# A change to a kernel

A Trainium2 kernel in Tile for eight cores. Each change is traced through the code before it is run; then its result is given, and at the end why.

## The inputs

From the reference program:

~~~python
kernel_name = 'mk_seq_preln_d1_jaxref_r8_dd3721'
_drawn_inputs = setup_float32
def setup_float32(seed: int=0):
    np.random.seed(seed)
    _w = jnp.asarray
    def _L0_attn_setup():
        import jax, jax.numpy as jnp
        import numpy as np
        B, L, D_IN, D_OUT, H, WIN = (1, 256, 128, 128, 16, 64)
        D_H = D_OUT // H
        key = jax.random.key(0)
        ks = jax.random.split(key, 5)
        s = 0.02
        return {'x': jax.random.normal(ks[0], (B, L, D_IN), dtype=jnp.float32), 'Wq': jax.random.normal(ks[1], (D_IN, D_OUT), dtype=jnp.float32) * s, 'Wk': jax.random.normal(ks[2], (D_IN, D_OUT), dtype=jnp.float32) * s, 'Wv': jax.random.normal(ks[3], (D_IN, D_OUT), dtype=jnp.float32) * s, 'Wo': jax.random.normal(ks[4], (D_OUT, D_IN), dtype=jnp.float32) * s}
    _L0_attn_in = _L0_attn_setup()
    def _L0_ffn_setup():
        import jax, jax.numpy as jnp
        import numpy as np
        TOP_K = 2
        CAPACITY_FACTOR = 1.0
        key = jax.random.key(0)
        ks = jax.random.split(key, 4)
        sl, bs, hs, ffn, E = (256, 8, 128, 512, 8)
        x = jax.random.normal(ks[0], (sl, bs, hs), dtype=jnp.float32)
        w_router = jax.random.normal(ks[1], (hs, E), dtype=jnp.float32) * 0.02
        w1 = jax.random.normal(ks[2], (E, hs, ffn), dtype=jnp.float32) * 0.02
        w2 = jax.random.normal(ks[3], (E, ffn, hs), dtype=jnp.float32) * 0.02
        bias = jnp.zeros((1, 1, hs), dtype=jnp.float32)
        return {'x': x, 'w_router': w_router, 'w1': w1, 'w2': w2, 'bias': bias}
    _L0_ffn_in = _L0_ffn_setup()
    _d = {'L0_attn_x': _L0_attn_in['x'], 'L0_attn_Wq': _L0_attn_in['Wq'], 'L0_attn_Wk': _L0_attn_in['Wk'], 'L0_attn_Wv': _L0_attn_in['Wv'], 'L0_attn_Wo': _L0_attn_in['Wo'], 'L0_ffn_w_router': _L0_ffn_in['w_router'], 'L0_ffn_w1': _L0_ffn_in['w1'], 'L0_ffn_w2': _L0_ffn_in['w2'], 'L0_ffn_bias': _L0_ffn_in['bias']}
    _x0 = _d['L0_attn_x']
    _d['L0_attn_x'] = jax.random.normal(jax.random.fold_in(jax.random.key(0), 1), (8, 1024, 128), dtype=_x0.dtype)
    del _x0
    return _d
def setup_float32(seed=0):
    import zlib
    import numpy as np
    out = dict(_drawn_inputs(seed))
    spreads = {'L0_ffn_bias': (0.0, 0.1)}
    factors = {'L0_attn_Wq': 8.0,
     'L0_attn_Wk': 8.0,
     'L0_attn_Wv': 8.0,
     'L0_attn_Wo': 7.971,
     'L0_ffn_w_router': 5.303,
     'L0_ffn_w1': 4.756,
     'L0_ffn_w2': 4.689}
    for name, (base, spread) in spreads.items():
        noise = np.random.default_rng([zlib.crc32(name.encode()), seed]).standard_normal(out[name].shape)
        drawn = base * np.exp(spread * noise) if base else spread * noise
        out[name] = jnp.asarray(drawn.astype(out[name].dtype))
    for name, factor in factors.items():
        out[name] = (out[name] * factor).astype(out[name].dtype)
    return out
def setup_inputs():
    return {k: jnp.asarray(v).astype(jnp.bfloat16) for k, v in setup_float32(0).items()}
~~~

## The kernel

This version passes the check below.

~~~python
import ml_dtypes
import numpy as np
import concourse.bass as bass
from concourse import mybir
F32 = mybir.dt.float32
BF16 = mybir.dt.bfloat16
F16 = mybir.dt.float16
ALU = mybir.AluOpType
AF = mybir.ActivationFunctionType
AX = mybir.AxisListType
CORES = ("core_a", "core_b", "hbm")
SSCALE = 2.0**-16
def input_shard_spec():
    return {"L0_attn_x": (CORES, None, None)}
def _consts():
    p = np.arange(128)
    s = p // 32
    i = p % 32
    ident = np.eye(128)
    selT = (i[:, None] == i[None, :]).astype(np.float32)
    c = np.arange(96)
    age = c[None, :] - i[:, None]
    tri = np.where((age >= 0) & (age < 64), 0.0, -30000.0)
    tri4 = np.tile(tri, (1, 4))
    hm = np.repeat(((p // 8) % 4)[:, None] == np.arange(4)[None, :], 32, axis=1)
    vm = np.repeat(s[:, None] == np.arange(4)[None, :], 8, axis=1)
    ca = np.concatenate([ident, selT, tri4, hm, vm], 1).astype(np.float16)
    iota = np.tile((1000 + np.arange(64))[None, :], (128, 1))
    lstrict = (p[:, None] < p[None, :]).astype(np.float32)
    cb = np.concatenate([lstrict, iota], 1).astype(np.float16)
    tb = np.tile(-1e-6 * np.arange(8), (128, 2))
    cf = tb.astype(np.float32)
    sones = (((np.arange(32) // 8)[None, :] == s[:, None]) * SSCALE).astype(ml_dtypes.bfloat16)
    lt = np.repeat((np.arange(8)[None, :] < np.arange(8)[:, None]), 8, axis=1)
    return ca, cb, cf, sones, lt.astype(np.float32)
def kernel(tc, ins, outs):
    nc = tc.nc
    x, out = ins["L0_attn_x"], outs[0]
    pid = nc.sync.partition_id()
    ca_d, cb_d, cf_d, so_d, lt_d = [nc.inline_tensor(a, name=f"cst{k}") for k, a in enumerate(_consts())]
    Q = range(4)
    with (
        tc.tile_pool(name="w", bufs=1) as wp,
        tc.tile_pool(name="act", bufs=1) as ap,
        tc.tile_pool(name="tmp", bufs=2) as tp,
        tc.tile_pool(name="psb", bufs=2, space=bass.MemoryType.PSUM) as pb,
        tc.tile_pool(name="psa", bufs=2, space=bass.MemoryType.PSUM) as pa,
        tc.tile_pool(name="pss", bufs=2, space=bass.MemoryType.PSUM) as pss,
    ):
        big = lambda: pb.tile([128, 2, 512], F32, name="big")
        accb = lambda: pa.tile([128, 512], F32, name="accb")
        sm = lambda: pss.tile([128, 512], F32, name="sm")
        sm16 = lambda: pss.tile([128, 1024], F16, name="sm16", tag="sm")
        xv = x[0].rearrange("(q p c) d -> p q c d", q=4, c=2)
        xs = [ap.tile([128, 2, 128], BF16, name=f"xs{q}") for q in Q]
        ca = wp.tile([128, 800], F16, name="ca")
        cf = wp.tile([128, 16], F32, name="cf")
        cb = wp.tile([128, 192], F16, name="cb")
        sones = wp.tile([128, 32], BF16, name="sones")
        wqkv = [wp.tile([128, 128], BF16, name=f"wqkv{k}") for k in range(4)]
        wr = wp.tile([128, 8], BF16, name="wr")
        bias = wp.tile([128, 128], BF16, name="bias")
        lt = wp.tile([128, 64], F32, name="lt")
        w1 = wp.tile([128, 8, 512], BF16, name="w1")
        w2 = wp.tile([128, 8, 4, 128], BF16, name="w2")
        nc.sync.dma_start(out=xs[0][:], in_=xv[:, 0])
        nc.scalar.dma_start(out=ca[:, 0:128], in_=ca_d[:, 0:128])
        nc.sync.dma_start(out=xs[1][:], in_=xv[:, 1])
        nc.scalar.dma_start(out=wqkv[0][:], in_=ins["L0_attn_Wq"][:, :])
        nc.sync.dma_start(out=wqkv[1][:], in_=ins["L0_attn_Wk"][:, :])
        nc.scalar.preload_act_table_set("natural_log_exp_and_others")
        nc.sync.dma_start(out=wqkv[2][:], in_=ins["L0_attn_Wv"][:, :])
        nc.sync.dma_start(out=ca[:, 128:800], in_=ca_d[:, 128:800])
        nc.sync.dma_start(out=xs[2][:], in_=xv[:, 2])
        nc.sync.dma_start(out=xs[3][:], in_=xv[:, 3])
        nc.sync.dma_start(out=sones[:], in_=so_d[:, :])
        nc.sync.dma_start(out=wqkv[3][:], in_=ins["L0_attn_Wo"][:, :])
        nc.sync.dma_start(out=wr[:], in_=ins["L0_ffn_w_router"][:, :])
        nc.sync.dma_start(out=cf[:], in_=cf_d[:, :])
        nc.sync.dma_start(out=cb[:], in_=cb_d[:, :])
        nc.sync.dma_start(out=bias[:], in_=ins["L0_ffn_bias"][0].broadcast_to([128, 128]))
        nc.sync.dma_start(out=lt[:], in_=lt_d[bass.ds(pid, 1), :].broadcast_to([128, 64]))
        for e2 in range(2):
            es = slice(4 * e2, 4 * e2 + 4)
            nc.sync.dma_start(out=w1[:, es], in_=ins["L0_ffn_w1"][es].rearrange("e h f -> h e f"))
        for e2 in range(2):
            es = slice(4 * e2, 4 * e2 + 4)
            nc.sync.dma_start(out=w2[:, es], in_=ins["L0_ffn_w2"][es].rearrange("e (f c) h -> f e c h", c=4))
        ident, selT, tri4 = ca[:, 0:128], ca[:, 128:256], ca[:, 256:640]
        hm = ca[:, 640:768].rearrange("p (s i) -> p s i", s=4)
        vm = ca[:, 768:800].rearrange("p (s d) -> p s d", s=4)
        lstrict, iota = cb[:, 0:128], cb[:, 128:192]
        ones = wp.tile([128, 128], F16, name="ones")
        mhalf = wp.tile([128, 2], F32, name="mhalf")
        nc.gpsimd.memset(mhalf[:], -0.5)
        eps = wp.tile([128, 1], F32, name="eps")
        nc.vector.memset(eps[:], 1e-5)
        nc.vector.memset(ones[:], 1.0)
        def bn(src):
            st = tp.tile([128, 2, 6], F32, name="st", bufs=4)
            mv = tp.tile([128, 2, 2], F32, name="mv", bufs=8)
            for c in range(2):
                nc.vector.bn_stats(out=st[:, c], in_=src[:, c])
            for c in range(2):
                nc.vector.bn_aggr(out=mv[:, c], in_=st[:, c])
            return mv
        def rstd_act(mv):
            r = tp.tile([128, 2], F32, name="rstd", bufs=8)
            nc.scalar.activation(r[:], mv[:, :, 1], AF.Ln, bias=eps[:])
            nc.scalar.activation(r[:], r[:], AF.Exp, scale=-0.5)
            return r
        def rstd_pool(mv):
            r = tp.tile([128, 2], F32, name="rstd", bufs=8)
            nc.gpsimd.tensor_scalar(out=r[:], in0=mv[:, :, 1], scalar1=1e-5, scalar2=None, op0=ALU.add)
            nc.gpsimd.tensor_tensor(out=r[:], in0=r[:], in1=mhalf[:], op=ALU.pow)
            return r
        def normalize(src, dst, mv, r):
            for c in range(2):
                nc.vector.tensor_scalar(
                    out=dst[:, c], in0=src[:, c], scalar1=mv[:, c, 0:1], scalar2=r[:, c : c + 1],
                    op0=ALU.subtract, op1=ALU.mult,
                )
        qT = [ap.tile([128, 320], F16, name=f"qT{q}") for q in Q]
        kx = [ap.tile([128, 8, 4, 32], F16, name=f"kx{q}") for q in Q]
        vx = [ap.tile([128, 8, 4, 4, 8], F16, name=f"vx{q}") for q in Q]
        kT = [ap.tile([128, 256], F16, name=f"kT{q}") for q in Q]
        vc = [ap.tile([128, 8, 4, 8], F16, name=f"vc{q}") for q in Q]
        xnT = [ap.tile([128, 256], F16, name=f"xnT{q}") for q in Q]
        nc.gpsimd.memset(qT[3][:, 256:320], 0.0)
        S = {}
        zr = wp.tile([128, 512], F16, name="zr")
        nc.vector.memset(zr[:], 0.0)
        wu = big()
        for k in range(7):
            nc.tensor.matmul(wu[:, 0], zr[:, 0:128], zr[:], start=True, stop=True)
        def h_bn(q):
            S["mv", q] = bn(xs[q])
        def h_rs(q):
            S["r", q] = rstd_act(S["mv", q])
        def h_norm(q):
            xn = tp.tile([128, 2, 128], F16, name="xn", bufs=3)
            normalize(xs[q], xn, S["mv", q], S["r", q])
            S["xn", q] = xn
        def h_T(q):
            ps = sm16()
            for c in range(2):
                nc.tensor.transpose(ps[:, c * 128 : (c + 1) * 128], S["xn", q][:, c], ident)
            S["hps", q] = ps
        def h_xt(q):
            nc.vector.tensor_copy(
                out=xnT[q][:].rearrange("p (t c) -> p c t", c=2),
                in_=S["hps", q][:, 0:256].rearrange("p (c t) -> p c t", c=2),
            )
        def h_qk(q):
            ps = sm()
            S["qk", q] = ps
            nc.tensor.matmul(ps[:, 0:256], wqkv[0][:], xnT[q][:], start=True, stop=True)
            nc.tensor.matmul(ps[:, 256:512], wqkv[1][:], xnT[q][:], start=True, stop=True)
        def h_cp(q):
            ps = S["qk", q]
            nc.scalar.copy(kT[q][:], ps[:, 256:512])
            nc.scalar.copy(qT[q][:, 0:256], ps[:, 0:256])
            if q:
                nc.gpsimd.tensor_copy(out=qT[q - 1][:, 256:320], in_=qT[q][:, 0:64])
        def h_kx(q, lo=0, n=8):
            sh = [128, n, 4, 32]
            nc.vector.tensor_tensor(
                out=kx[q][:, lo : lo + n],
                in0=kT[q][:].rearrange("p (b i) -> p b i", i=32)[:, lo : lo + n].unsqueeze(2).broadcast_to(sh),
                in1=hm.unsqueeze(1).broadcast_to(sh), op=ALU.mult,
            )
        def h_v(q):
            ps = sm()
            for b in range(8):
                for s in range(4):
                    nc.tensor.matmul(
                        ps[32 * s : 32 * s + 32, 32 * b : 32 * b + 32], xnT[q][:, 32 * b : 32 * b + 32],
                        wqkv[2][:].rearrange("p (g s d) -> p g s d", g=4, s=4)[:, :, s], start=True, stop=True,
                    )
            S["v", q] = ps
        def h_vc(q, dve=False):
            ps = S["v", q]
            if dve:
                nc.vector.tensor_copy(out=vc[q][:].rearrange("p b g d -> p (b g d)"), in_=ps[:, 0:256])
            else:
                nc.scalar.copy(vc[q][:].rearrange("p b g d -> p (b g d)"), ps[:, 0:256])
        def h_vx(q):
            sh = [128, 32, 4, 8]
            nc.vector.tensor_tensor(
                out=vx[q][:].rearrange("p b g s d -> p (b g) s d"),
                in0=vc[q][:].rearrange("p b g d -> p (b g) d").unsqueeze(2).broadcast_to(sh),
                in1=vm.unsqueeze(1).broadcast_to(sh), op=ALU.mult,
            )
        acc = [None] * 4
        first = [0] * 4
        tri2 = tri4.rearrange("p (j k c) -> p j k c", j=4, k=3)[:, :, 0:3:2]
        quads = [slice(32 * g, 32 * g + 32) for g in range(4)]
        def sc(G, gp):
            q, u = divmod(G, 2)
            ps = big()
            S["sc", G, gp] = ps
            for gg in range(2):
                r = quads[2 * gp + gg]
                nc.tensor.matmul(
                    ps[:, gg, 0:384].rearrange("p (j k c) -> p j k c", j=4, k=3)[:, :, 0:3:2],
                    selT[r], tri2[r], start=True, stop=False, skip_group_check=True,
                )
            for j in range(4):
                b = 4 * u + j
                for gg in range(2):
                    r = quads[2 * gp + gg]
                    nc.tensor.matmul(
                        ps[:, gg, j * 96 : (j + 1) * 96], kx[q][r, b].rearrange("p s i -> p (s i)"),
                        qT[q][r, b * 32 : b * 32 + 96], start=False, stop=True, skip_group_check=True,
                    )
        def ex_(G, gp):
            P = tp.tile([128, 2, 384], BF16, name="P", bufs=6)
            nc.scalar.activation(P[:], S["sc", G, gp][:, :, 0:384], AF.Exp, scale=8.0**-0.5)
            S["P", G, gp] = P
        def pv(G):
            q, u = divmod(G, 2)
            Ps = [S["P", G, 0], S["P", G, 1]]
            if G == 0:
                acc[0] = accb()
            if u == 1 and q < 3:
                acc[q + 1] = accb()
            for j in range(4):
                b = 4 * u + j
                gb = 8 * q + b
                for qq in (q, q + 1):
                    lo, hi = max(32 * gb, 256 * qq), min(32 * gb + 96, 256 * qq + 256)
                    if lo >= hi or qq > 3:
                        continue
                    for k in range(2):
                        for g in range(4):
                            lhsT = vx[q][:, b, g].rearrange("p s d -> p (s d)") if k == 0 else sones[:]
                            oo = k * 256 - 256 * qq
                            nc.tensor.matmul(
                                acc[qq][quads[g], lo + oo : hi + oo], lhsT,
                                Ps[g // 2][:, g % 2, j * 96 + lo - 32 * gb : j * 96 + hi - 32 * gb],
                                start=(first[qq] < 4), stop=False, skip_group_check=True,
                            )
                            first[qq] += 1
        def warm(q, n):
            for k in range(n):
                nc.tensor.matmul(acc[q][:], zr[:, 0:128], zr[:], start=False, stop=False, skip_group_check=True)
        x2 = [ap.tile([128, 2, 128], F32, name=f"x2{q}") for q in Q]
        xf = [ap.tile([128, 2, 128], F16, name=f"xf{q}") for q in Q]
        sel = ap.tile([128, 4, 2, 8], F16, name="sel")
        lg = ap.tile([128, 4, 2, 8], F32, name="lg")
        m8 = ap.tile([128, 4, 2, 8], F32, name="m8")
        OH = [ap.tile([128, 2, 8, 64], F16, name=f"OH{q}") for q in Q]
        def p_ls(q):
            ls = tp.tile([128, 256], F32, name="ls")
            S["ls", q] = ls
            nc.scalar.activation(ls[:], acc[q][:, 256:512], AF.Ln)
            nc.scalar.activation(ls[:], ls[:], AF.Exp, scale=-1.0)
        def p_ctx(q):
            ls = S["ls", q]
            ctx = ap.tile([128, 256], F16, name=f"ctx{q}")
            nc.vector.scalar_tensor_tensor(
                out=ctx[:], in0=acc[q][:, 0:256], scalar=SSCALE, in1=ls[:], op0=ALU.mult, op1=ALU.mult
            )
            S["ctx", q] = ctx
        def p_wo(q):
            ps = sm()
            S["pps", q] = ps
            for c in range(2):
                nc.tensor.matmul(
                    ps[:, c * 128 : c * 128 + 128], S["ctx", q][:].rearrange("p (t c) -> p c t", c=2)[:, c], wqkv[3][:],
                    start=True, stop=True,
                )
        def p_res(q):
            ps = S["pps", q]
            nc.vector.tensor_tensor(
                out=x2[q][:], in0=ps[:, 0:256].rearrange("p (c d) -> p c d", c=2), in1=xs[q][:], op=ALU.add
            )
            S["mv2", q] = bn(x2[q])
            S["r2", q] = rstd_pool(S["mv2", q])
        def p_norm(q):
            normalize(x2[q], xf[q], S["mv2", q], S["r2", q])
            nc.gpsimd.tensor_tensor(
                out=x2[q][:], in0=x2[q][:], in1=bias[:].unsqueeze(1).broadcast_to([128, 2, 128]), op=ALU.add
            )
        def p_T(q):
            xt_ps = S["pps", q][:, 256:384].bitcast(F16)
            for c in range(2):
                nc.tensor.transpose(xt_ps[:, c * 128 : (c + 1) * 128], xf[q][:, c], ident)
        def p_xf(q):
            ps = S["pps", q]
            xfT = tp.tile([128, 256], F16, name="xfT")
            S["xfT", q] = xfT
            nc.vector.tensor_copy(out=xfT[:], in_=ps[:, 256:384].bitcast(F16))
        def p_lg(q):
            ps = S["pps", q]
            xfT = S["xfT", q]
            for c in range(2):
                nc.tensor.matmul(
                    ps[:, 384 + c * 8 : 392 + c * 8], xfT[:, c * 128 : (c + 1) * 128], wr[:], start=True, stop=True
                )
        def p_rt(q):
            ps = S["pps", q]
            nc.vector.tensor_tensor(
                out=lg[:, q], in0=ps[:, 384:400].rearrange("p (c e) -> p c e", c=2),
                in1=cf[:].rearrange("p (c e) -> p c e", c=2), op=ALU.add,
            )
            for c in range(2):
                nc.vector.max(out=m8[:, q, c], in_=lg[:, q, c])
            nc.vector.tensor_tensor(
                out=sel[:, q], in0=lg[:, q], in1=m8[:, q, :, 1:2].broadcast_to([128, 2, 8]), op=ALU.is_ge
            )
        def p_rk(q):
            ps = S["pps", q]
            nc.tensor.matmul(
                ps[:, 448:464], lstrict, sel[:, q].rearrange("p c e -> p (c e)"), start=True, stop=True
            )
        def p_qv(q):
            ps = S["pps", q]
            qv = tp.tile([128, 16, 2], F16, name="qv", bufs=4)
            S["qv", q] = qv
            nc.vector.scalar_tensor_tensor(
                out=qv[:], in0=sel[:, q].rearrange("p c e -> p (c e)").unsqueeze(2).broadcast_to([128, 16, 2]), scalar=1000.0, in1=ps[:, 448:464].unsqueeze(2).broadcast_to([128, 16, 2]),
                op0=ALU.mult, op1=ALU.add,
            )
        def p_oh(q, eng=None):
            qv = S["qv", q]
            (eng or nc.vector).tensor_tensor(
                out=OH[q][:].rearrange("p c e (j k) -> p (c e) j k", k=2), in0=qv[:].unsqueeze(2).broadcast_to([128, 16, 32, 2]),
                in1=iota.rearrange("p (j k) -> p j k", k=2).unsqueeze(1).broadcast_to([128, 16, 32, 2]), op=ALU.is_equal,
            )
        W16 = ap.tile([128, 64, 2], F16, name="W16")
        ct = ap.tile([128, 8], F32, name="ct")
        cts = ap.tile([128, 8, 8], F32, name="cts")
        rks = ap.tile([128, 64], F32, name="rks")
        ex = ap.tile([128, 8, 8], F32, name="rex")
        def r_cnt():
            cps = sm()
            S["cps"] = cps
            nc.tensor.matmul(cps[:, 0:64], ones[:], sel[:].rearrange("p q c e -> p (q c e)"), start=True, stop=True)
        def r_send(cc, recv):
            cps = S["cps"]
            nc.vector.tensor_reduce(
                out=ct[:], in_=cps[:, 0:64].rearrange("p (a e) -> p e a", e=8), axis=AX.X, op=ALU.add
            )
            S["inc"] = cc.remote_dma_broadcast_einops(cts[:], ct[:], remote_sem=recv, repeat="R p f -> S p R f")
        def r_rank():
            sh = [128, 4, 2, 8]
            rps = sm()
            rv = rps[:, 0:64].rearrange("p (q c e) -> p q c e", q=4, c=2)
            for c in range(2):
                nc.tensor.matmul(
                    rv, lstrict, sel[:, :, c : c + 1].broadcast_to(sh), start=(c == 0), stop=False, skip_group_check=True
                )
            nc.tensor.matmul(rv[:, :, 1], ident, sel[:, :, 0], start=False, stop=False, skip_group_check=True)
            for q in range(3):
                for c in range(2):
                    nc.tensor.matmul(
                        rps[:, 16 * (q + 1) : 64], ones[:],
                        sel[:, q, c : c + 1].broadcast_to([128, 2 * (3 - q), 8]),
                        start=False, stop=False, skip_group_check=True,
                    )
            nc.vector.tensor_copy(out=rks[:], in_=rps[:, 0:64])
        def r_soft():
            l3 = lg[:].rearrange("p q c e -> p (q c) e")
            m3 = m8[:].rearrange("p q c e -> p (q c) e")
            d = tp.tile([128, 8, 8], F32, name="rd")
            nc.vector.tensor_tensor(out=d[:], in0=l3, in1=m3[:, :, 0:1].broadcast_to([128, 8, 8]), op=ALU.subtract)
            t = tp.tile([128, 8, 8], F32, name="rt")
            tanh = nc.scalar.activation(t[:], d[:], AF.Tanh, scale=0.5)
            nc.vector.tensor_scalar(out=d[:], in0=t[:], scalar1=-1.0, scalar2=1.0, op0=ALU.mult, op1=ALU.add)
            nc.vector.reciprocal(out=d[:], in_=d[:])
            nc.vector.scalar_tensor_tensor(out=ex[:], in0=t[:], scalar=1.0, in1=d[:], op0=ALU.add, op1=ALU.mult)
            se = tp.tile([128, 8], F32, name="se")
            nc.vector.tensor_reduce(out=se[:], in_=ex[:], axis=AX.X, op=ALU.add)
            nc.vector.reciprocal(out=se[:], in_=se[:])
            s3 = sel[:].rearrange("p q c e -> p (q c) e")
            nc.vector.tensor_tensor(out=ex[:], in0=ex[:], in1=se[:].unsqueeze(2).broadcast_to([128, 8, 8]), op=ALU.mult)
            nc.vector.tensor_tensor(out=ex[:], in0=ex[:], in1=s3, op=ALU.mult)
        def r_valid(cc, recv):
            cc.wait_inc(recv, S["inc"], acquire=[cts[:]])
            cm = tp.tile([128, 8, 8], F32, name="cm")
            nc.vector.tensor_tensor(out=cm[:], in0=cts[:], in1=lt[:].rearrange("p (a b) -> p a b", a=8), op=ALU.mult)
            base = tp.tile([128, 8], F32, name="base")
            nc.vector.tensor_reduce(out=base[:], in_=cm[:].rearrange("p r e -> p e r"), axis=AX.X, op=ALU.add)
            rk = tp.tile([128, 8, 8], F32, name="rk")
            nc.vector.tensor_tensor(
                out=rk[:], in0=rks[:].rearrange("p (a e) -> p a e", e=8),
                in1=base[:].unsqueeze(1).broadcast_to([128, 8, 8]), op=ALU.add,
            )
            nc.vector.scalar_tensor_tensor(
                out=W16[:], in0=rk[:].rearrange("p a e -> p (a e)").unsqueeze(2).broadcast_to([128, 64, 2]), scalar=2047.5,
                in1=ex[:].rearrange("p a e -> p (a e)").unsqueeze(2).broadcast_to([128, 64, 2]), op0=ALU.is_lt, op1=ALU.mult,
            )
        mine = [ap.tile([128, 256], BF16, name=f"mine{q}") for q in Q]
        every = [ap.tile([128, 8, 256], BF16, name=f"every{q}") for q in Q]
        def f_gather(q):
            xg = tp.tile([128, 8, 2, 64], F16, name="xg")
            S["xg", q] = xg
            ps = big()
            S["gps", q] = ps
            for c in range(2):
                nc.tensor.matmul(
                    ps[:, c], xf[q][:, c], OH[q][:, c].rearrange("p e j -> p (e j)"), start=True, stop=True
                )
        def f_xg(q):
            ps, xg = S["gps", q], S["xg", q]
            nc.scalar.copy(xg[:].rearrange("p e c j -> p c e j"), ps[:].rearrange("p c (e j) -> p c e j", e=8))
        def f_up(q, e2):
            ps = big()
            for ee in range(2):
                e = 2 * e2 + ee
                for f in range(4):
                    nc.tensor.matmul(
                        ps[:, ee, f * 128 : f * 128 + 128], w1[:, e].rearrange("p (f c) -> p c f", c=4)[:, f],
                        S["xg", q][:, e].rearrange("p c j -> p (c j)"), start=True, stop=True,
                    )
            h = tp.tile([128, 2, 4, 128], BF16, name="hT", bufs=12)
            nc.scalar.activation(h[:].rearrange("p a f s -> p a (f s)"), ps[:], AF.Gelu_apprx_tanh)
            S["h", q, e2] = h
        def f_ow(q):
            ow = tp.tile([128, 2, 8, 64], F16, name="ow")
            S["ow", q] = ow
            nc.vector.tensor_tensor(
                out=ow[:].rearrange("p c e (j k) -> p (c e) j k", k=2),
                in0=OH[q][:].rearrange("p c e (j k) -> p (c e) j k", k=2),
                in1=W16[:, 16 * q : 16 * q + 16].unsqueeze(2).broadcast_to([128, 16, 32, 2]), op=ALU.mult,
            )
        def f_oht(q):
            tps = sm16()
            S["tps", q] = tps
            for e in range(8):
                for c in range(2):
                    nc.tensor.transpose(
                        tps[64 * c : 64 * c + 64, 128 * e : 128 * e + 128], S["ow", q][:, c, e], ident
                    )
        def f_ohc(q):
            OHT = tp.tile([128, 8, 128], F16, name="OHT")
            nc.vector.tensor_copy(out=OHT[:].rearrange("p e t -> p (e t)"), in_=S["tps", q][:])
            S["OHT", q] = OHT
        def f_down(q, e2):
            if e2 % 2 == 0:
                S["y", q, e2 // 2] = accb()
            yv = S["y", q, e2 // 2][:].rearrange("p (e d) -> p e d", e=4)
            for ee in range(2):
                e = 2 * e2 + ee
                for f in range(4):
                    nc.tensor.matmul(
                        yv[:, e % 4], S["h", q, e2][:, ee, f], w2[:, e, f], start=(f == 0), stop=(f == 3)
                    )
        def f_ys(q, e4):
            if e4 == 0:
                S["ys", q] = tp.tile([128, 8, 128], F16, name="ys", bufs=3)
            nc.vector.tensor_copy(
                out=S["ys", q][:, 4 * e4 : 4 * e4 + 4], in_=S["y", q, e4][:].rearrange("p (e d) -> p e d", e=4)
            )
        def f_comb(q):
            ops = big()
            S["ops", q] = ops
            for e in range(8):
                for c in range(2):
                    nc.tensor.matmul(
                        ops[:, c, 0:128], S["OHT", q][64 * c : 64 * c + 64, e], S["ys", q][64 * c : 64 * c + 64, e],
                        start=(e == 0), stop=(e == 7),
                    )
        def f_out(q):
            ops = S["ops", q]
            nc.vector.tensor_tensor(
                out=mine[q][:].rearrange("p (c d) -> p c d", c=2), in0=ops[:, :, 0:128], in1=x2[q][:], op=ALU.add
            )
        def ship(q, cc, sem):
            inc = cc.remote_dma_broadcast_einops(every[q][:], mine[q][:], remote_sem=sem, repeat="R p f -> S p R f")
            cc.wait_inc(sem, inc, acquire=[every[q][:]])
            nc.sync.dma_start(
                out=out[:, 256 * q : 256 * q + 256, :].rearrange("r (p c) d -> p r (c d)", c=2), in_=every[q][:]
            )
        ET = mybir.EngineType
        with tc.collective(
            replica_groups=[list(range(8))], shared_outs=[cts[:]] + [e[:] for e in every], sems=5
        ) as cc, tc.manual_schedule(engines={ET.PE, ET.Activation, ET.DVE}):
            h_bn(0)
            h_bn(1)
            h_rs(0)
            h_rs(1)
            h_norm(0)
            h_T(0)
            h_xt(0)
            h_qk(0)
            h_norm(1)
            h_T(1)
            h_v(0)
            h_cp(0)
            h_vc(0)
            h_xt(1)
            h_qk(1)
            h_kx(0, 0, 4)
            h_cp(1)
            sc(0, 0)
            sc(0, 1)
            ex_(0, 0)
            h_kx(0, 4, 4)
            h_bn(2)
            h_bn(3)
            h_v(1)
            ex_(0, 1)
            h_vx(0)
            h_kx(1)
            h_rs(2)
            h_rs(3)
            h_vc(1)
            sc(1, 0)
            sc(1, 1)
            ex_(1, 0)
            ex_(1, 1)
            h_norm(2)
            h_T(2)
            h_norm(3)
            pv(0)
            h_xt(2)
            h_vx(1)
            h_T(3)
            sc(2, 0)
            h_qk(2)
            h_cp(2)
            sc(2, 1)
            ex_(2, 0)
            ex_(2, 1)
            h_xt(3)
            h_kx(2)
            pv(1)
            h_qk(3)
            h_v(2)
            sc(3, 0)
            warm(1, 1)
            sc(3, 1)
            h_cp(3)
            h_vc(2, True)
            ex_(3, 0)
            ex_(3, 1)
            h_vx(2)
            h_kx(3)
            pv(2)
            h_v(3)
            h_vc(3, True)
            sc(4, 0)
            p_ls(0)
            p_ctx(0)
            ex_(4, 0)
            sc(4, 1)
            ex_(4, 1)
            h_vx(3)
            pv(3)
            p_wo(0)
            p_res(0)
            sc(5, 0)
            warm(2, 1)
            p_ls(1)
            p_ctx(1)
            ex_(5, 0)
            sc(5, 1)
            ex_(5, 1)
            pv(4)
            p_wo(1)
            p_norm(0)
            p_T(0)
            p_xf(0)
            p_res(1)
            sc(6, 0)
            p_lg(0)
            p_rt(0)
            sc(6, 1)
            ex_(6, 0)
            ex_(6, 1)
            pv(5)
            p_rk(0)
            p_norm(1)
            p_qv(0)
            sc(7, 0)
            p_T(1)
            p_ls(2)
            p_oh(0)
            p_ctx(2)
            ex_(7, 0)
            sc(7, 1)
            ex_(7, 1)
            p_wo(2)
            pv(6)
            p_xf(1)
            p_res(2)
            p_lg(1)
            p_rt(1)
            f_gather(0)
            f_xg(0)
            pv(7)
            p_rk(1)
            p_ls(3)
            nc.scalar.preload_act_table_set("gelu_apprx_tanh_and_others")
            p_norm(2)
            p_ctx(3)
            p_qv(1)
            f_up(0, 0)
            p_T(2)
            p_wo(3)
            p_oh(1)
            p_xf(2)
            p_res(3)
            p_lg(2)
            f_gather(1)
            p_rt(2)
            p_rk(2)
            f_xg(1)
            f_up(0, 1)
            p_norm(3)
            p_T(3)
            p_qv(2)
            f_down(0, 0)
            p_xf(3)
            p_lg(3)
            f_up(0, 2)
            p_rt(3)
            f_down(0, 1)
            r_cnt()
            p_rk(3)
            r_send(cc, cc.sems[0])
            p_qv(3)
            f_ys(0, 0)
            f_up(0, 3)
            f_down(0, 2)
            p_oh(2)
            f_up(1, 0)
            f_down(0, 3)
            r_rank()
            f_ys(0, 1)
            r_soft()
            f_up(1, 1)
            f_down(1, 0)
            f_gather(2)
            f_xg(2)
            f_up(1, 2)
            f_down(1, 1)
            f_ys(1, 0)
            p_oh(3)
            f_up(1, 3)
            f_down(1, 2)
            f_up(2, 0)
            f_down(1, 3)
            r_valid(cc, cc.sems[0])
            f_ow(0)
            f_ys(1, 1)
            f_up(2, 1)
            f_oht(0)
            f_ohc(0)
            f_down(2, 0)
            f_gather(3)
            f_xg(3)
            f_up(2, 2)
            f_ow(1)
            f_comb(0)
            f_out(0)
            ship(0, cc, cc.sems[1])
            f_down(2, 1)
            f_ys(2, 0)
            f_oht(1)
            f_up(2, 3)
            f_ohc(1)
            f_down(2, 2)
            f_ow(2)
            f_up(3, 0)
            f_comb(1)
            f_out(1)
            ship(1, cc, cc.sems[2])
            f_down(2, 3)
            f_ys(2, 1)
            f_ow(3)
            f_up(3, 1)
            f_oht(2)
            f_ohc(2)
            f_down(3, 0)
            f_up(3, 2)
            f_comb(2)
            f_out(2)
            ship(2, cc, cc.sems[3])
            f_down(3, 1)
            f_ys(3, 0)
            f_oht(3)
            f_ohc(3)
            f_up(3, 3)
            f_down(3, 2)
            f_down(3, 3)
            f_ys(3, 1)
            f_comb(3)
            f_out(3)
            ship(3, cc, cc.sems[4])
~~~

## The check

Each version is built for the chip and then run in the instruction-level simulator with its race detector on. The run must end, and the outputs must be finite and agree with the reference within bounds. A version can fail by a data race, a semaphore race, a deadlock, NaN or inf, wrong values, a read of memory that it has not written, or a refusal by the build. The simulator fills memory that was never written with NaN and refuses most reads of bytes that still belong to an earlier tile. Tile gives a tile its slot at its first write; tiles of one tag take their slots in the order in which the code first writes them, while other ready work may be reordered; a deadlock over slots is found when the kernel is built. The race detector takes semaphore waits and drains, with what follows from them, as order. Queue order serves between TensorE's matmuls and transposes, except in the row-tile case below; on another engine it does not order a compute instruction's write after an earlier compute instruction's read, whatever the distance. It also counts as data races, when nothing orders them, two engines on one PSUM bank and 32-partition quadrant, reads included; two matmuls from different row tiles of one tiling mode into one bank and quadrant; and two Pool instructions in which different Q7 cores both read or both write the same 16 partitions, the cores being counted from each operand's start partition. A wait on an engine's compute instruction covers its earlier compute instructions. Most reads of SBUF or PSUM bytes last written under another tensor's name are refused, padding included.

## Change 1, to the kernel above

~~~diff
--- before.py
+++ after.py
@@ -25,7 +25,7 @@
     hm = np.repeat(((p // 8) % 4)[:, None] == np.arange(4)[None, :], 32, axis=1)
     vm = np.repeat(s[:, None] == np.arange(4)[None, :], 8, axis=1)
     ca = np.concatenate([ident, selT, tri4, hm, vm], 1).astype(np.float16)
-    iota = np.tile((1000 + np.arange(64))[None, :], (128, 1))
+    iota = np.tile((1000 + np.arange(128))[None, :], (128, 1))
     lstrict = (p[:, None] < p[None, :]).astype(np.float32)
     cb = np.concatenate([lstrict, iota], 1).astype(np.float16)
     tb = np.tile(-1e-6 * np.arange(8), (128, 2))
@@ -39,6 +39,7 @@
     pid = nc.sync.partition_id()
     ca_d, cb_d, cf_d, so_d, lt_d = [nc.inline_tensor(a, name=f"cst{k}") for k, a in enumerate(_consts())]
     Q = range(4)
+    ET = mybir.EngineType
     with (
         tc.tile_pool(name="w", bufs=1) as wp,
         tc.tile_pool(name="act", bufs=1) as ap,
@@ -55,7 +56,7 @@
         xs = [ap.tile([128, 2, 128], BF16, name=f"xs{q}") for q in Q]
         ca = wp.tile([128, 800], F16, name="ca")
         cf = wp.tile([128, 16], F32, name="cf")
-        cb = wp.tile([128, 192], F16, name="cb")
+        cb = wp.tile([128, 256], F16, name="cb")
         sones = wp.tile([128, 32], BF16, name="sones")
         wqkv = [wp.tile([128, 128], BF16, name=f"wqkv{k}") for k in range(4)]
         wr = wp.tile([128, 8], BF16, name="wr")
@@ -89,7 +90,7 @@
         ident, selT, tri4 = ca[:, 0:128], ca[:, 128:256], ca[:, 256:640]
         hm = ca[:, 640:768].rearrange("p (s i) -> p s i", s=4)
         vm = ca[:, 768:800].rearrange("p (s d) -> p s d", s=4)
-        lstrict, iota = cb[:, 0:128], cb[:, 128:192]
+        lstrict, iota = cb[:, 0:128], [cb[:, 128:192], cb[:, 192:256]]
         ones = wp.tile([128, 128], F16, name="ones")
         mhalf = wp.tile([128, 2], F32, name="mhalf")
         nc.gpsimd.memset(mhalf[:], -0.5)
@@ -326,10 +327,11 @@
             qv = S["qv", q]
             (eng or nc.vector).tensor_tensor(
                 out=OH[q][:].rearrange("p c e (j k) -> p (c e) j k", k=2), in0=qv[:].unsqueeze(2).broadcast_to([128, 16, 32, 2]),
-                in1=iota.rearrange("p (j k) -> p j k", k=2).unsqueeze(1).broadcast_to([128, 16, 32, 2]), op=ALU.is_equal,
+                in1=iota[0].rearrange("p (j k) -> p j k", k=2).unsqueeze(1).broadcast_to([128, 16, 32, 2]), op=ALU.is_equal,
             )
         W16 = ap.tile([128, 64, 2], F16, name="W16")
         ct = ap.tile([128, 8], F32, name="ct")
+        ovf = ap.tile([128, 1], mybir.dt.int32, name="ovf")
         cts = ap.tile([128, 8, 8], F32, name="cts")
         rks = ap.tile([128, 64], F32, name="rks")
         ex = ap.tile([128, 8, 8], F32, name="rex")
@@ -343,6 +345,62 @@
                 out=ct[:], in_=cps[:, 0:64].rearrange("p (a e) -> p e a", e=8), axis=AX.X, op=ALU.add
             )
             S["inc"] = cc.remote_dma_broadcast_einops(cts[:], ct[:], remote_sem=recv, repeat="R p f -> S p R f")
+        def r_flag():
+            nc.vector.tensor_reduce(out=ovf[:], in_=S["cps"][:, 0:64], axis=AX.X, op=ALU.max)
+        def r_over():
+            rv = nc.values_load(ovf[0:1, 0:1], engines=(ET.PE, ET.Activation, ET.DVE), min_val=0, max_val=128)
+            with tc.If(rv > 64):
+                op = lambda n, *shape: tp.tile([128, *shape], F16, name="ov" + n, bufs=1)
+                B = big()
+                oh, ow, xg, wt = op("h", 2, 8, 64), op("w", 2, 8, 64), op("x", 8, 2, 64), op("t", 8, 128)
+                h = tp.tile([128, 8, 4, 128], BF16, name="ovg", bufs=1)
+                ys = op("y", 8, 128)
+                pairs = lambda t: t[:].rearrange("p c e (j k) -> p (c e) j k", k=2)
+                wide = lambda t: t.unsqueeze(2).broadcast_to([128, 16, 32, 2])
+                tps = B[:, 0].bitcast(F16)
+                for q in Q:
+                    nc.vector.tensor_tensor(
+                        out=pairs(oh), in0=wide(S["qv", q][:]),
+                        in1=iota[1].rearrange("p (j k) -> p j k", k=2).unsqueeze(1).broadcast_to([128, 16, 32, 2]),
+                        op=ALU.is_equal,
+                    )
+                    nc.vector.tensor_tensor(
+                        out=pairs(ow), in0=pairs(oh), in1=wide(W16[:, 16 * q : 16 * q + 16]), op=ALU.mult
+                    )
+                    for e in range(8):
+                        for c in range(2):
+                            nc.tensor.transpose(tps[64 * c : 64 * c + 64, 128 * e : 128 * e + 128], ow[:, c, e], ident)
+                    nc.vector.tensor_copy(out=wt[:].rearrange("p e t -> p (e t)"), in_=tps)
+                    for c in range(2):
+                        nc.tensor.matmul(
+                            B[:, c], xf[q][:, c], oh[:, c].rearrange("p e j -> p (e j)"), start=True, stop=True
+                        )
+                    nc.scalar.copy(
+                        xg[:].rearrange("p e c j -> p c e j"), B[:].rearrange("p c (e j) -> p c e j", e=8)
+                    )
+                    for e in range(8):
+                        for f in range(4):
+                            nc.tensor.matmul(
+                                B[:, e % 2, f * 128 : f * 128 + 128], w1[:, e].rearrange("p (f c) -> p c f", c=4)[:, f],
+                                xg[:, e].rearrange("p c j -> p (c j)"), start=True, stop=True,
+                            )
+                        nc.scalar.activation(
+                            h[:, e].rearrange("p f s -> p (f s)"), B[:, e % 2], AF.Gelu_apprx_tanh
+                        )
+                    for e in range(8):
+                        for f in range(4):
+                            nc.tensor.matmul(
+                                B[:, e // 4, e % 4 * 128 : e % 4 * 128 + 128], h[:, e, f], w2[:, e, f],
+                                start=(f == 0), stop=(f == 3),
+                            )
+                    nc.vector.tensor_copy(out=ys[:].rearrange("p (a e) d -> p a (e d)", a=2), in_=B[:])
+                    for e in range(8):
+                        for c in range(2):
+                            nc.tensor.matmul(
+                                B[:, c, 0:128], wt[64 * c : 64 * c + 64, e], ys[64 * c : 64 * c + 64, e],
+                                start=(e == 0), stop=(e == 7),
+                            )
+                    nc.vector.tensor_tensor(out=x2[q][:], in0=B[:, :, 0:128], in1=x2[q][:], op=ALU.add)
         def r_rank():
             sh = [128, 4, 2, 8]
             rps = sm()
@@ -473,7 +531,6 @@
             nc.sync.dma_start(
                 out=out[:, 256 * q : 256 * q + 256, :].rearrange("r (p c) d -> p r (c d)", c=2), in_=every[q][:]
             )
-        ET = mybir.EngineType
         with tc.collective(
             replica_groups=[list(range(8))], shared_outs=[cts[:]] + [e[:] for e in every], sems=5
         ) as cc, tc.manual_schedule(engines={ET.PE, ET.Activation, ET.DVE}):
@@ -621,6 +678,7 @@
             r_cnt()
             p_rk(3)
             r_send(cc, cc.sems[0])
+            r_flag()
             p_qv(3)
             f_ys(0, 0)
             f_up(0, 3)
@@ -644,6 +702,7 @@
             f_up(2, 0)
             f_down(1, 3)
             r_valid(cc, cc.sems[0])
+            r_over()
             f_ow(0)
             f_ys(1, 1)
             f_up(2, 1)
~~~

### Trace

1. Hunks in order.
 - `_consts`: `iota` widens from 64 to 128 columns (1000..1127), so `cb` has 256 F16 columns.
 - `ET` moves to the top of `kernel`; its later definition goes.
 - The `cb` tile grows to `[128, 256]`.
 - `iota` becomes a list of two column views of `cb`.
 - `p_oh` reads `iota[0]`.
 - New `ovf` [128,1] int32 in pool `act`.
 - New `r_flag`: a DVE max of `cps[:, 0:64]` into `ovf`.
 - New `r_over`: a register load, then `tc.If(rv > 64)` with one `big` PSUM tile `B` (two banks), six tiles in `tmp` with `bufs=1`, and work on PE, ACT and DVE that ends in an update of `x2[q]`.
 - Calls: `r_flag()` after `r_send`, `r_over()` after `r_valid`.

2. Constants. `np.concatenate([lstrict, iota], 1)` gives 128+128 = 256 columns, and `nc.sync.dma_start(out=cb[:], in_=cb_d[:, :])` fills exactly 256. The views 128:192 and 192:256 lie inside the tile. F16 is exact for integers up to 2048, so 1127 is exact. `p_oh` sees 1000..1063 as before. `ET` is now defined before both uses, `r_over` and `manual_schedule`.

3. Does `r_flag` read live PSUM? The tag "sm" has two slots. Near the call the order is `p_wo(3)` (pps of q=3), `cps`, then `rps` in `r_rank`. `rps` takes the slot of `cps`, whose last reader is `r_flag`, written before `r_rank`. The next "sm" tile, in `f_oht(0)`, takes the slot of pps 3, long after `p_qv(3)`. `cps[:, 0:64]` is completely written by the ones matmul in `r_cnt`. No slot cycle forms, because `r_flag` is on DVE ahead of every later claimant.

4. Is the reduce legal? There is one PSUM input, read by DVE, with output in SBUF. The counts are whole numbers from 0 to 128, exact in fp32 and in int32. The op is max, not a sum, so int32 output loses nothing; a builder check on low-precision accumulation has no accumulation here. The output is 4-byte and aligned. `cps` is [128, 64] reduced along X to [128, 1], matching `ovf`.

5. Who writes `ovf` before the load? `r_flag` writes all 128 partitions, and `values_load(ovf[0:1, 0:1], ...)` comes later in program order. PE and ACT need a cross-engine wait on DVE, which Tile generates from the access history. DVE's own load also needs an order against the reduce; Tile tracks it too. The value is at most 128, equal to `max_val=128`. The count covers 128 tokens per (q, c, e), so 128 is the true limit. The three engines given are exactly those that act inside the branch: `nc.vector`, `nc.tensor` and `nc.scalar` only. No Pool or SP instruction is in the body.

6. Space. New in `tmp`: `ovh`, `ovw`, `ovx`, `ovt` and `ovy` at 2,048 B each, 10,240 B; `ovg` 8·4·128·2 = 8,192 B. That is 18 KiB plus 128 B for `cb` and a little for `ovf`. The existing large items are `w1`/`w2` 16 KiB, `every` 16 KiB, `hT` 24 KiB, `P` 9 KiB, `kx`/`vx`/`OH` 24 KiB, and smaller ones; the sum is near 145 KiB. About 163 KiB stands far below the roughly 208 KiB that the Trainium skill, SBUF, gives as usable. PSUM gains no tag: `big` uses 2 slots of 2 banks, `accb` 2, `sm` 2, still 8 banks.

7. Can `B` deadlock for a slot? Before it the `big` tiles are `f_up(1, 3)` and `f_up(2, 0)`; both are read by Gelu activations written before `r_over`. The first of them frees a slot with no dependence on the branch. After the branch `f_up(2, 1)` takes the other slot, and `B`'s last reader, the DVE add of q=3, is inside the branch. `hT` has 12 buffers and is not used here. No wait runs backward.

8. Do the inputs of the branch survive? `qv` has `bufs=4` and exactly four tiles are made, q=0..3, so `S["qv", 0]` is not recycled by `S["qv", 3]`. `W16` is written whole in `r_valid`, immediately before. `xf[q]` are single named tiles, not rewritten. `x2[q]` was last written by Pool in `p_norm(q)`, and first read afterwards by `f_out(0)`, which stands after `r_over`. The added DVE update precedes that.

9. Trip q=0. `oh` marks slots 1064..1127; unselected tokens have `qv` = rank ≤ 127 and match nothing. The transposes fill F16 columns 0..1023 of bank 0 on partitions 64c..64c+63: 8·128 columns, all written before `wt` copies them. The gather writes `B[:, 0]` and `B[:, 1]`, 512 columns each; bank 0 must wait for the DVE copy. `xg` is copied out before the up matmuls reuse bank 0.

10. Up loop: e=0 writes bank 0 and ACT reads it; e=1 writes bank 1 meanwhile; e=2 writes bank 0 again after ACT e=0. A middle trip, e=4, and the last, e=7, alternate likewise. Does ACT collide with PE? A same-bank pair within one tensor is serialized by Tile's bank tracking, and the other bank is a separate SRAM. The down loop begins on bank 0 after ACT e=6 and on bank 1 after ACT e=7.

11. Accumulation flags: down runs f=0..3 per e, one group closed before the next, so `start` in the same bank clears no open group; the Trainium skill, PSUM, says it clears bits, not data. In the combine c=0 uses row tile 0 and bank 0, c=1 row tile 64 and bank 1, so no two row tiles share a bank. The preceding 128-row matmuls are separated from them by the `ys` copy that supplies the operand and reads both banks. For q=1..3 the next bank-0 transpose waits for the DVE add of the previous q.

12. Layouts: `ys` splits eight experts as a=2, e=4 against `B`'s two banks, matching `e // 4` and `e % 4 * 128`. `wt` row 64c+j meets `ys` row 64c+j. The result [token, c, d] matches `x2[q]`. With two tensor inputs, the last add has only one in PSUM. Dtype pairs repeat those of `f_up`, `f_down` and `f_comb`, and each operand's contraction size agrees: 128, or 64 on both sides.

13. Skipped branch. The mean count is 128·2/8 = 32, so 64 needs double popularity; layer-normalized near-isotropic tokens make that very unlikely. When skipped, `x2` is unchanged and no later line reads a tile born inside. When taken, the update adds the missing slots, so either path is right. Could the skip lose a wait, such as DVE on Pool's `x2` write, needed by `f_out`? Tile owns semaphores across an `If`, which is one discrete unit; its merging code is not printed, so a fault there cannot be claimed. The same holds for an `If` within `manual_schedule` and `collective`: no printed line forbids it.

14. Activation tables: the body uses Gelu and copy, with the gelu set already preloaded; r_soft's Tanh is unchanged. A reload at a new block would cost time only.

15. Weighing: no fault follows from the printed lines. The riskiest new access is the three-engine load of `ovf`, closed by `r_flag` writing `ovf[:]` earlier and Tile's tracking. The residual risk is the builder's treatment of a branch inside the manual schedule. The forecast is a pass.

Verdict before the run: it passes the check (chance of passing: 73 in 100).

### Result

The version passed the check.

## Why change 1 passed

A near version deadlocked:

~~~text
concourse.bass_interp.DeadlockException: Deadlock detected!
Tile xg_1356 (needed by I-1354, BassTileConditionalBlock from kernel.py::354) is waiting for a slot of tag 'xg' (without tag= or offset=, a tile's tag is its name) of pool 'tmp' (bufs=2); only 1 of that tag's slots is held (by xg_1268), but this control-flow block can't start until as many are free as its body uses.
If the tiles on a line above must be live at the same time, raise bufs= for their tag or give some of them another tag.
Core 0, ins I-1860, InstTensorTensor from kernel.py::446 deadlocked waiting for instruction I-1740, InstTensorTensor from kernel.py::446 to start in instruction I-1860
[cut]
~~~

From that version to this one (the hunks that bear on the fault; 3 others are left out):

~~~diff
--- before.py
+++ after.py
@@ -252,6 +252,4 @@
         m8 = ap.tile([128, 4, 2, 8], F32, name="m8")
         OH = [ap.tile([128, 2, 8, 64], F16, name=f"OH{q}") for q in Q]
-        OH = OH + [ap.tile([128, 2, 8, 64], F16, name="OHx")] * 4
-        xf = xf + xf
         def p_ls(q):
             ls = tp.tile([128, 256], F32, name="ls")
@@ -353,18 +351,55 @@
             rv = nc.values_load(ovf[0:1, 0:1], engines=(ET.PE, ET.Activation, ET.DVE), min_val=0, max_val=128)
             with tc.If(rv > 64):
-                for q in range(4, 8):
-                    p_oh(q)
-                    f_gather(q)
-                    f_xg(q)
-                    f_ow(q)
-                    f_oht(q)
-                    f_ohc(q)
-                    for e2 in range(4):
-                        f_up(q, e2)
-                        f_down(q, e2)
-                        if e2 % 2:
-                            f_ys(q, e2 // 2)
-                    f_comb(q)
-                    f_out(q)
+                op = lambda n, *shape: tp.tile([128, *shape], F16, name="ov" + n, bufs=1)
+                B = big()
+                oh, ow, xg, wt = op("h", 2, 8, 64), op("w", 2, 8, 64), op("x", 8, 2, 64), op("t", 8, 128)
+                h = tp.tile([128, 8, 4, 128], BF16, name="ovg", bufs=1)
+                ys = op("y", 8, 128)
+                pairs = lambda t: t[:].rearrange("p c e (j k) -> p (c e) j k", k=2)
+                wide = lambda t: t.unsqueeze(2).broadcast_to([128, 16, 32, 2])
+                tps = B[:, 0].bitcast(F16)
+                for q in Q:
+                    nc.vector.tensor_tensor(
+                        out=pairs(oh), in0=wide(S["qv", q][:]),
+                        in1=iota[1].rearrange("p (j k) -> p j k", k=2).unsqueeze(1).broadcast_to([128, 16, 32, 2]),
+                        op=ALU.is_equal,
+                    )
+                    nc.vector.tensor_tensor(
+                        out=pairs(ow), in0=pairs(oh), in1=wide(W16[:, 16 * q : 16 * q + 16]), op=ALU.mult
+                    )
+                    for e in range(8):
+                        for c in range(2):
+                            nc.tensor.transpose(tps[64 * c : 64 * c + 64, 128 * e : 128 * e + 128], ow[:, c, e], ident)
+                    nc.vector.tensor_copy(out=wt[:].rearrange("p e t -> p (e t)"), in_=tps)
+                    for c in range(2):
+                        nc.tensor.matmul(
+                            B[:, c], xf[q][:, c], oh[:, c].rearrange("p e j -> p (e j)"), start=True, stop=True
+                        )
+                    nc.scalar.copy(
+                        xg[:].rearrange("p e c j -> p c e j"), B[:].rearrange("p c (e j) -> p c e j", e=8)
+                    )
+                    for e in range(8):
+                        for f in range(4):
+                            nc.tensor.matmul(
+                                B[:, e % 2, f * 128 : f * 128 + 128], w1[:, e].rearrange("p (f c) -> p c f", c=4)[:, f],
+                                xg[:, e].rearrange("p c j -> p (c j)"), start=True, stop=True,
+                            )
+                        nc.scalar.activation(
+                            h[:, e].rearrange("p f s -> p (f s)"), B[:, e % 2], AF.Gelu_apprx_tanh
+                        )
+                    for e in range(8):
+                        for f in range(4):
+                            nc.tensor.matmul(
+                                B[:, e // 4, e % 4 * 128 : e % 4 * 128 + 128], h[:, e, f], w2[:, e, f],
+                                start=(f == 0), stop=(f == 3),
+                            )
+                    nc.vector.tensor_copy(out=ys[:].rearrange("p (a e) d -> p a (e d)", a=2), in_=B[:])
+                    for e in range(8):
+                        for c in range(2):
+                            nc.tensor.matmul(
+                                B[:, c, 0:128], wt[64 * c : 64 * c + 64, e], ys[64 * c : 64 * c + 64, e],
+                                start=(e == 0), stop=(e == 7),
+                            )
+                    nc.vector.tensor_tensor(out=x2[q][:], in0=B[:, :, 0:128], in1=x2[q][:], op=ALU.add)
         def r_rank():
             sh = [128, 4, 2, 8]
~~~

The place most easily broken is slot supply for the conditional block. The near version's message states the rule: the block "can't start until as many are free as its body uses", yet "only 1 of that tag's slots is held (by xg_1268)" in tag 'xg' with `bufs=2`. Its body called `p_oh(q)` through `f_out(q)` for four q, so it drew on tags shared with the surrounding pipeline; its four `xg` tiles need both slots of 'xg', and one is held. At `r_over()` the tile from `f_gather(2)` is still live: `f_up(2, 0)` has run, while `f_up(2, 1)` to `f_up(2, 3)` come after the block in the manual order. That tile cannot be released before the block, and the block cannot start without its slot.

The passing version gives its SBUF tiles private tags through `name="ov" + n, bufs=1` and `name="ovg", bufs=1`, and reuses them for all four q. The only shared tag from which the body takes a new tile is "big": one tile, `B = big()`. Both earlier holders, in `f_up(1, 3)` and `f_up(2, 0)`, are read by Gelu activations issued before the block, so that slot can be freed. `accb` and `sm`, which the old body also drew, are not used. Of the removed tags the printed part of the message, which is cut, names only 'xg'; that others would also have blocked is likely, not run.

On a chip. No chip run of this version is shown, and a pass in the simulator leaves that open.

The trace in hindsight. The forecast was right. Step 7 decided it for the one shared tag, "big": its earlier holders are read before the block. The trace did not state the block-wide slot rule, nor that the private `ov` tags avoid the still-live `xg` of q=2; step 6 lists those tags only for space.

Steps 13 and 15 left open a branch inside the manual schedule and collective; the pass settles that it builds and runs in the simulator. Whether any count exceeded 64, and so whether the body ran, is not printed.

To carry over. When adding a `tc.If` to a manually ordered pipeline, check for each tag its body uses that enough slots can be free before the block starts, counting tiles whose remaining readers stand after it. Private tags reused inside the body avoid such a wait.
